# A change to a kernel

A Trainium2 kernel in raw Bass. Each change is traced through the code before it is run; then its result is given, and at the end why.

## The inputs

From the reference program:

~~~python
kernel_name = 'mk_decoder_postln_d1_seqx_r4_e0d5b6'
~~~

The reference program's inputs, by name, type and shape:

~~~text
x: float32 [2, 1024, 256]
ctx_1024: float32 [2, 77, 256]
mask_BxSxS2_ik1: int32 [2, 1024, 77]
L0_attn_Wq: float32 [256, 256]
L0_attn_Wk: float32 [256, 256]
L0_attn_Wv: float32 [256, 256]
L0_xattn_Wq: float32 [256, 256]
L0_xattn_bq: float32 [256]
L0_xattn_Wk: float32 [256, 256]
L0_xattn_bk: float32 [256]
L0_xattn_Wv: float32 [256, 256]
L0_xattn_bv: float32 [256]
L0_xattn_Wo: float32 [256, 256]
L0_xattn_bo: float32 [256]
L0_ffn_Wg: float32 [256, 8]
L0_ffn_bg: float32 [8]
L0_ffn_W1: float32 [8, 256, 512]
L0_ffn_b1: float32 [8, 512]
L0_ffn_W2: float32 [8, 512, 256]
L0_ffn_b2: float32 [8, 256]
L0_ffn_gamma: float32 [256]
L0_ffn_beta: float32 [256]
~~~

## The kernel

This version passes the check below. Parts that the changes do not touch are left out, as marked.

~~~python
from contextlib import ExitStack
import concourse.bass as bass
from concourse import mybir
ALU = mybir.AluOpType
ACT = mybir.ActivationFunctionType
AX_X = mybir.AxisListType.X
F32 = mybir.dt.float32
BF16 = mybir.dt.bfloat16
I32 = mybir.dt.int32
U32 = mybir.dt.uint32
P = 128
B, S, D = 2, 1024, 256
H, HD = 16, 16
SC = 77
NE, F = 8, 512
NT = B * S // P
C2 = D // P
TG = B * S // 512
# ... lines 19 to 31 left out
FAR = 3
HALF = H // 2
VC = -(-HALF * SC // P)
VROWS = [min(P, HALF * SC - c * P) for c in range(VC)]
TURNS = [[(h, c) for c in range(VC - 1)] for h in range(2)] + [[(h, VC - 1) for h in range(2)]]
V_RUNS = []
for _h in range(HALF):
    _s = 0
    while _s < SC:
        _r = _h * SC + _s
        _n = min(SC - _s, P - _r % P)
        V_RUNS.append((_h, _s, _n, _r // P, _r % P))
# ... lines 44 to 55 left out
HT = NT // 2
HB = (2 * S + NE * (P - 1)) // P
XROWS = HB * P
# ... lines 59 to 64 stand in the diff
            return ctx.enter_context(nc.sbuf_tensor(name, shape, dt))
        def sem(name):
            return ctx.enter_context(nc.semaphore(name))
        bank = [ctx.enter_context(nc.psum_tensor(f"bank{i}", [P, 512], F32)) for i in range(4, 8)]
        quad = ctx.enter_context(nc.psum_tensor("quad", [P, 4, 512], F32))
        bank = [quad[:, i, :] for i in range(4)] + [b[:, :] for b in bank]
        scratch = {w: nc.dram_tensor(f"{w}_parts", (2 * B, 3, HD, 2 * GH * S), BF16, kind="Internal").ap()
                   for w in "qk"}
        w1d = nc.dram_tensor("w1_split", (P, NE, 2 * C2 * F), BF16, kind="Internal").ap()
        w2d = nc.dram_tensor("w2_split", (P, NE, 2 * FC * D), BF16, kind="Internal").ap()
        xs = [nc.dram_tensor(f"x_sorted{h}", (XROWS, 2 * D), BF16, kind="Internal").ap() for h in range(2)]
        ys = [nc.dram_tensor(f"y_sorted{h}", (HB * P, D), F32, kind="Internal").ap() for h in range(2)]
        ident = sb("ident", [P, P])
# ... lines 78 to 80 left out
        before = sb("before", [P, P])
        before16 = sb("before16", [P, P], BF16)
        ones16 = sb("ones16", [P, P], BF16)
        wqkv = sb("wqkv", [P, 3, C2, D])
        w_in = {n: wqkv[:, i, :, :] for i, n in enumerate(("wq", "wk", "wv"))}
        w_in.update({n: sb(n, [P, C2, D]) for n in ("cwq", "cwk", "cwv", "cwo")})
        x2T = wqkv[:, 0:2, :, :].rearrange("p a c d -> p (a c d)").rearrange("p (c q) -> p c q", c=C2)
        xres = sb("xres", [P, NT, D])
        attn = sb("attn", [P, 4, 4, 4, GH * HD])
        acc = attn[:, :, :, :, :].rearrange("p a k q c -> p (a k q c)").rearrange("p (n d) -> p n d", d=D)
        xrow = attn[:, :, :, :, :].rearrange("p a k q c -> p (a k q c)").bitcast(BF16).rearrange("p (n d) -> p n d", d=2 * D)
# ... lines 92 to 94 left out
        ctxT = context.enter_context(nc.sbuf_tensor("ctxT", [P, C2, B * SC], F32))
        k2T = context.enter_context(nc.sbuf_tensor("k2T", [P, 2, B * SC], F32))
        v2 = context.enter_context(nc.sbuf_tensor("v2", [SC, B, D], F32))
# ... lines 98 to 106 left out
        rowof = sb("rowof", [P, 2, NT], U32)
# ... lines 108 to 177 left out
        b2 = sb("b2", [P, NE, D])
        loaded = {n: sem(n) for n in ("const_loaded", "soon_loaded", "late_loaded")}
        w_loaded = [sem(f"w_loaded{i}") for i in range(3)]
        xT_loaded = [sem(f"xT_loaded{i}") for i in range(TG)]
# ... lines 182 to 198 left out
        q2_ready, q2_done = sem("q2_ready"), sem("q2_done")
        s2_ready, s2_taken, s2_max, s2_shifted, p2_exp = map(sem, ("s2_ready", "s2_taken", "s2_max", "s2_shifted", "p2_exp"))
        s2_summed, s2_recip, p2_done, p2_turned, pT_done = map(sem, ("s2_summed", "s2_recip", "p2_done", "p2_turned", "pT_done"))
        o2_ready, o2T_done = sem("o2_ready"), sem("o2T_done")
        y2_ready, y2_done = sem("y2_ready"), sem("y2_done")
        x2_done, x2_turned, x2T_done, xrow_done, xlow_done = map(sem, ("x2_done", "x2_turned", "x2T_done", "xrow_done", "xlow_done"))
        logits_ready, gap_done, gap_exp, stat_done, mom_done = map(sem, ("logits_ready", "gap_done", "gap_exp", "stat_done", "mom_done"))
        pool_chain, xb_done = sem("pool_chain"), sem("xb_done")
        last_done = sem("last_done")
        logits_taken, constants_set, constants_done = sem("logits_taken"), sem("constants_set"), sem("constants_done")
        w_fetched = [sem("w1_fetched"), sem("w2_fetched")]
        out_done = sem("out_done")
        w_split, w_loaded_all, b2_loaded = map(sem, ("w_split", "w_loaded_all", "b2_loaded"))
        w_stored = [sem("w1_stored"), sem("w2_stored")]
        zeros_set = sem("zeros_set")
        filled, scattered = [sem(f"filled{h}") for h in range(2)], [sem(f"scattered{h}") for h in range(2)]
        chosen_done, ranks_ready, row_done, tab_done = map(sem, ("chosen_done", "ranks_ready", "row_done", "tab_done"))
# ... lines 216 to 218 left out
        y_ready, y_done = sem("y_ready"), sem("y_done")
        ys_stored = [sem(f"ys_stored{i}") for i in range(YB)]
        yg_loaded = [sem(f"yg_loaded{i}") for i in range(HT)]
# ... lines 222 to 224 left out
        MOMENTS = [o for o in ORDER if o[1] < TG - 1]
        EARLY = [(0, p) for p in range(16)] + [(1, p) for p in range(AHEAD)]
        EARLY = [EARLY[2 * i:2 * i + 2] for i in range(8)] + [[e] for e in EARLY[16:20]] + [EARLY[20:]]
# ... lines 228 to 235 stand in the diff
        MIX, FIRST, LAST, SHOWN = (HB + 6, HB + 8), (HB + 10, HB + 12), (HB + 14, HB + 15), (HB + 17, HB + 18)
        QK_JOBS, V_JOBS = 4 * TG, 2 * TG
        QK_BANK = [4 + n % 2 for n in range(QK_JOBS)]
# ... lines 239 to 242 left out
        def _(sp):
            sp.dma_start(w_in["wq"][:, :, :], t["wqT"].rearrange("(c p) n -> p c n", p=P)).then_inc(w_loaded[0], 16)
            for g in range(TG):
                sp.dma_start(xT[:, :, g * 512:(g + 1) * 512],
                             t["xT"].rearrange("(c p) n -> p c n", p=P)[:, :, g * 512:(g + 1) * 512]).then_inc(xT_loaded[g], 16)
                if g == 0:
                    for i, n in enumerate(("wk", "wv")):
                        sp.dma_start(w_in[n][:, :, :], t[n + "T"].rearrange("(c p) n -> p c n", p=P)).then_inc(w_loaded[i + 1], 16)
                    sp.dma_start(ident[:, :], t["ident"]).then_inc(loaded["const_loaded"], 16)
            def load_late():
                late = [(w_in[n][:, :, :], t[n].rearrange("(c p) n -> p c n", p=P)) for n in ("cwq", "cwo")]
                late += [(before[:, :], t["before"]), (b1[:, :, :], t["b1"].rearrange("e (c p) -> p e c", p=P)),
                         (maski, t["mask"].rearrange("(n p) s -> p n s", p=P)),
                         (xres[:, :, :], t["x"].rearrange("(n p) d -> p n d", p=P))]
                assert len(late) == LATE
                with nc.allow_non_contiguous_dma(reason="the small bias of the experts goes over the partitions"):
                    for dst, src in late:
                        sp.dma_start(dst, src).then_inc(loaded["late_loaded"], 16)
            def store_parts(n):
                g, job = n // 4, n % 4
                w, half, b = "qk"[job // 2], job % 2, g // 2
                sp.wait_ge(parts_done, n + 1)
                for part in range(3):
                    layout = {"q": "d (h j s) -> h j d s", "k": "d (j h s) -> h j d s"}[w]
                    dst = scratch[w][b * 2 + half, part, :, :].rearrange(layout, h=2, s=512)[g % 2]
                    sp.dma_start(dst, parts[:, n % 3, part, :]).then_inc(parts_stored[n % 3], 16)
            def load_group(pair, slot):
                for row, part, n in Q_BLOCKS:
                    src = scratch["q"][bass.ds(pair, 1), part:part + n, :, :].rearrange("o r d (h g s) -> g (o r d) h s", h=2, g=2)[slot]
                    sp.dma_start(qstack[slot][row:row + n * HD, :, :, :].rearrange("p h j s -> p h (j s)"), src).then_inc(stack_loaded[slot], 16)
                for row, part, n in K_BLOCKS:
                    src = scratch["k"][bass.ds(pair, 1), part:part + n, :, :].rearrange("o r d (g s) -> g (o r d) s", g=2)[slot]
                    sp.dma_start(kstack[slot][row:row + n * HD, :, :].rearrange("p j s -> p (j s)"), src).then_inc(stack_loaded[slot], 16)
                sp.dma_start(vslot[slot][:, :, :, :].rearrange("p k j c -> p (k j c)"),
                             v_all[:, bass.ds(pair * 2 + slot, 1), :, :, :].rearrange("p o k j c -> p (o k j c)")).then_inc(vslot_loaded[slot], 16)
            def load_negmax(rows_done, k1):
                slot, half = unit_slot(k1), k1 % 2
                sp.wait_ge(neg_rows, rows_done)
# ... lines 281 to 285 left out
            for i in range(3):
                sp.wait_ge(parts_stored[i], 48 * len(range(i, 8, 3)))
            sp.wait_ge(v_done, 4)
# ... lines 289 to 295 left out
            for i in range(3):
                sp.wait_ge(parts_stored[i], 48 * len(range(i, QK_JOBS, 3)))
            sp.wait_ge(v_done, V_JOBS)
            sp.wait_ge(v2_done, 1)
            sp.wait_ge(v2_zeroed, 1)
            for h, s0, n, c, row in V_RUNS:
                sp.dma_start(vbd[row:row + n, :, :, c, h * HD:(h + 1) * HD].rearrange("p b h d -> p (b h) d"),
                             v2[s0:s0 + n, :, :].rearrange("p b (h d) -> p (b h) d", h=2)[:, :, h * HD:(h + 1) * HD]).then_inc(v2_placed, 16)
            def sp_unit(it, k, last):
# ... lines 305 to 307 left out
                if k % 2 == 1 and not last:
                    sp.wait_ge(probs_used, u * STEPS + (STEPS + PR))
# ... lines 310 to 316 left out
            for k in range(2):
                sp.wait_ge(w_stored[k], NE * 16)
            sp.wait_ge(o_normed, UNITS + 1)
            sp.dma_start(w1[:, :, :, :, :].rearrange("p e h c f -> p (e h c f)"), w1d.rearrange("p e n -> p (e n)")).then_inc(w_loaded_all, 16)
            sp.dma_start(w2[:, :, :, :, :].rearrange("p e h c f -> p (e h c f)"), w2d.rearrange("p e n -> p (e n)")).then_inc(w_loaded_all, 16)
            def load_block(m):
                h, i = m // HB, m % HB
                if i == 0:
                    sp.wait_ge(scattered[h], 16 * 2 * HT)
                if m >= XB:
                    sp.wait_ge(xb_turned, m - XB + 1)
                sp.dma_start(xb[:, m % XB, :], xs[h][i * P:(i + 1) * P, :]).then_inc(xb_loaded[m % XB], 16)
            def store_block(m):
                h, i = m // HB, m % HB
                sp.wait_ge(y_done, m + 1)
                sp.dma_start(ys[h][i * P:(i + 1) * P, :], ysb[:, m % YB, :]).then_inc(ys_stored[m % YB], 16)
            def store_tiles(g, k):
                for n in range(4 * g, 4 * g + 4):
                    if g < TG - 1:
                        sp.wait_ge(out_done, n + 1)
                    else:
# ... lines 338 to 348 stand in the diff
                store_block(m)
                for g in range(2):
# ... lines 351 to 354 left out
            sp.wait_ge(out_stored, 16 * NT)
        @block.tensor
        def _(pe):
            def project(g, between=lambda: None):
                pe.wait_ge(xT_loaded[g], 16)
                for job in range(4):
# ... lines 361 to 367 left out
                    for c in range(C2):
                        between()
                        mm = pe.matmul(bank[QK_BANK[n]], w[:, c, half * P:half * P + P], xT[:, c, g * 512:g * 512 + 512],
                                       start=(c == 0), stop=(c == C2 - 1))
# ... lines 372 to 443 left out
            project(TG - 1, next_pairs)
# ... lines 445 to 450 left out
            def turn_x1(g):
# ... lines 452 to 455 left out
                elif g == 1:
                    pe.wait_ge(o_normed, UNITS + 1)
                elif g > 1:
                    pe.wait_ge(y2_done, g * 4 - 4)
                for c in range(C2):
                    for i in range(4):
                        tr = pe.transpose(bank[X1_BANK[g] + c][:, i * P:i * P + P], x1[:, i, c * P:c * P + P], ident[:, :])
                    tr.then_inc(x1_turned, 1)
            def project_q2(g, half):
                if half == 0:
                    pe.wait_ge(x1T_done, g * 2 + 2)
                for c in range(C2):
                    mm = pe.matmul(bank[Q2_BANK[g] + half], w_in["cwq"][:, c, half * P:half * P + P], x1T[:, c, :], start=(c == 0), stop=(c == C2 - 1))
                mm.then_inc(q2_ready, 1)
            def scores2(n, half):
                g, i = n // 4, n % 4
                if i == 0:
                    pe.wait_ge(q2_done, g * 2 + half + 1)
# ... lines 474 to 479 stand in the diff
                                   start=True, stop=True)
                if half == 1:
                    mm.then_inc(s2_ready, 1)
            def turn_probs(n, between):
                pe.wait_ge(p2_done, n + 1)
                for j, chunks in enumerate(TURNS):
                    m = 3 * n + j
                    if m >= 2:
                        pe.wait_ge(pT_done, m - 1)
                    for k, (half, c) in enumerate(chunks):
                        flat = sc2[:, n % SR, half * HALF:(half + 1) * HALF, :].rearrange("p h s -> p (h s)")
                        tr = pe.transpose(bank[4 + m % 2][0:VROWS[c], k * P:k * P + P], flat[:, c * P:c * P + VROWS[c]], ident[:, :])
                    tr.then_inc(p2_turned, 1)
                    if j:
                        between(j - 1)
            def values2(g):
                pe.wait_ge(pT_done, 12 * g + 12)
# ... lines 497 to 504 stand in the diff
                                       start=(c == 0), stop=(c == VC - 1))
                    mm.then_inc(o2_ready, 1)
            def project_o2(g):
                pe.wait_ge(o2T_done, g * 2 + 2)
                for i in range(4):
                    for c in range(C2):
                        mm = pe.matmul(bank[6 + i // 2][:, (i % 2) * D:(i % 2 + 1) * D], o2T[:, c, i * P:i * P + P], w_in["cwo"][:, c, :],
                                       start=(c == 0), stop=(c == C2 - 1))
# ... lines 513 to 529 stand in the diff
                                       start=(c == 0), stop=(c == C2 - 1))
                mm.then_inc(logits_ready, 1)
            def rank(g):
# ... lines 533 to 539 stand in the diff
                for i in range(4):
                    n = 4 * (g % 2) + i
                    pe.matmul(RANKS[h][:, n, :], before16[:, :], chosen[:, 4 * g + i, :], start=(n == 0), stop=True, skip_group_check=True)
                    later = chosen[:, 4 * g + i:4 * g + i + 1, :].to_broadcast([P, HT - n, NE])
                    mm = pe.matmul(RANKS[h][:, n + 1:HT + 1, :], ones16[:, :], later, start=(n == 0), stop=True, skip_group_check=True)
                mm.then_inc(ranks_ready, 1)
# ... lines 546 to 549 left out
            def turn_out(u):
# ... lines 551 to 553 left out
                for qt in range(4):
                    tr = pe.transpose(bank[7][:, qt * P:qt * P + P], outT[:, qt * P:qt * P + P], ident[:, :])
                tr.then_inc(o_turned, 1)
            def unit(it, k, last):
                u = it * 4 + k
                def ahead(i):
                    if i < STEPS:
                        scores(u, k, i)
                    elif not (last and k == 3):
# ... lines 563 to 579 left out
                for m in range(KT):
# ... lines 581 to 594 left out
                    if last and k == 3:
                        if m == 0:
                            turn_x1(0)
                        elif m == 1:
# ... lines 599 to 601 left out
                        elif m in START2:
# ... lines 603 to 615 left out
            for n in range(NT):
                g, i = n // 4, n % 4
                def next_scores(half):
                    if n + FAR < NT:
                        scores2(n + FAR, half)
                if i == 1 and g < TG - 1:
                    turn_probs(n, lambda k: [project_q2(g + 1, half) for half in range(2)] if k == 0 else None)
                    for half in range(2):
                        next_scores(half)
                else:
# ... lines 626 to 648 stand in the diff
            def hidden(m):
                h, i = m // HB, m % HB
                pe.wait_ge(tab_done, h + 1)
                e = pe.value_load(tab[0:1, h, i:i + 1], min_val=0, max_val=NE - 1)
                if m == 0:
                    pe.wait_ge(w_loaded_all, 32)
                    pe.wait_ge(s2_taken, NT)
                pe.wait_ge(xbT_done, m + 1)
# ... lines 657 to 663 stand in the diff
                        mm = pe.matmul(bank[m % 3][:, fc * P:(fc + 1) * P], w1[:, bass.ds(e, 1), half, c, fc * P:(fc + 1) * P].rearrange("p o f -> p (o f)"),
                                       xbT[:, m % 3, 2 * part + c, :], start=(k == 0), stop=(k == len(terms) - 1))
                mm.then_inc(h_ready, 1)
                return e
            def output(m, e):
# ... lines 669 to 676 stand in the diff
                for k, (a, half, fc) in enumerate(terms):
# ... lines 678 to 699 stand in the diff
            def split(n):
                hi, mid, low = (parts[:, n % 3, i, :] for i in range(3))
                dve.wait_ge(hi_done, n + 1)
# ... lines 703 to 710 left out
            dve.tensor_tensor(v2[:, :, :], bank[7][0:SC, :].rearrange("p (b d) -> p b d", b=B),
                              rows["cbv"][0:SC, :].rearrange("p (o d) -> p o d", o=1).to_broadcast([SC, B, D]), ALU.add).then_inc(v2_done, 1)
# ... lines 713 to 718 left out
            constant(dve.tensor_tensor(upto[:, :, :], iota[:, 0:NE].rearrange("p (o e) -> p o e", o=1).to_broadcast([P, NE, NE]),
                                       iota[:, 0:NE].rearrange("p (e o) -> p e o", o=1).to_broadcast([P, NE, NE]), ALU.is_le))
# ... lines 721 to 750 left out
            def start_moments(lo, hi):
                row = [lnv[:, i, lo:hi] for i in range(8)]
                me, ve, mo, vo = (stats[:, lo:hi, i] for i in (1, 2, 4, 5))
                dve.tensor_tensor(row[T1], ve, vo, ALU.add).then_inc(chain, 1)
                dve.tensor_tensor(row[MEAN], me, mo, ALU.add).then_inc(chain, 1)
                links[0] += 2
                link(dve.tensor_tensor(row[T0], me, mo, ALU.subtract))
                dve.tensor_scalar(row[MEAN], row[MEAN], 0.5, None, ALU.mult).then_inc(chain, 1)
                dve.tensor_tensor(row[T0], row[T0], row[T0], ALU.mult).then_inc(chain, 1)
                links[0] += 2
                link(dve.tensor_scalar(row[T1], row[T1], 1.0 / D, EPS, ALU.mult, ALU.add))
                dve.scalar_tensor_tensor(row[VAR], row[T0], 0.25, row[T1], ALU.mult, ALU.add).then_inc(root_wanted, 1)
            def root_moments(lo, hi):
                row = [lnv[:, i, lo:hi] for i in range(8)]
                roots[0] += 1
                dve.wait_ge(root_done, roots[0])
                link(dve.tensor_tensor(row[T0], row[ROOT], row[ROOT], ALU.mult))
                link(dve.scalar_tensor_tensor(row[T0], row[T0], -0.5, row[VAR], ALU.mult, ALU.mult))
                link(dve.scalar_tensor_tensor(row[RSTD], row[T0], 1.5, row[ROOT], ALU.add, ALU.mult))
            def moments(lo, hi):
                start_moments(lo, hi)
                root_moments(lo, hi)
# ... lines 773 to 795 left out
            def take(n):
                dve.wait_ge(s2_ready, n + 1)
                if n >= SR:
                    dve.wait_ge(p2_turned, 3 * (n - SR) + 3)
                dve.tensor_tensor(sc2[:, n % SR, :, :].rearrange("p (e h) s -> p e h s", e=4),
                                  quad[:, :, 0:4 * SC].rearrange("p e (h s) -> p e h s", s=SC),
                                  cap[:, n:n + 1, :].rearrange("p o (u s) -> p o u s", u=1).to_broadcast([P, 4, 4, SC]),
                                  ALU.min).then_inc(s2_taken, 1)
                dve.wait_ge(s2_taken, n + 1)
# ... lines 805 to 810 left out
            def residual2(g):
                dve.wait_ge(x1b_done, 4 * g + 4)
                for i in range(5):
                    n = 4 * g + i
                    if i < 4:
                        dve.wait_ge(y2_ready, (n | 1) + 1)
                        dve.tensor_tensor(xres[:, n, :], bank[6 + i // 2][:, (i % 2) * D:(i % 2 + 1) * D], xres[:, n, :], ALU.add).then_inc(y2_done, 1)
                    if i:
                        dve.wait_ge(y2_done, n)
                        bn = dve.bn_stats(stats[:, n - 1, :], xres[:, n - 1, :])
                return bn
            def norm_x2(g):
                for n in range(4 * g, 4 * g + 4):
                    dve.tensor_scalar(xres[:, n, :], xres[:, n, :], lnv[:, MEAN, n:n + 1], lnv[:, RSTD, n:n + 1],
                                      ALU.subtract, ALU.mult).then_inc(x2_done, 1)
            def top_two(g):
                tiles = slice(4 * g, 4 * g + 4)
                dve.wait_ge(logits_ready, g + 1)
                dve.tensor_tensor(logits[:, tiles, :], LOGITS[g].rearrange("p (n e) -> p n e", e=NE),
                                  bg[:, :].rearrange("p (o e) -> p o e", o=1).to_broadcast([P, 4, NE]), ALU.add).then_inc(logits_taken, 1)
                dve.wait_ge(logits_taken, g + 1)
                for n in range(4 * g, 4 * g + 4):
                    mx = dve.max(top[:, n, :], logits[:, n, :])
                link(mx)
                for n in range(4 * g, 4 * g + 4):
                    mx = dve.max_index(topi[:, n, :], top[:, n, :], logits[:, n, :])
                link(mx)
                link(dve.tensor_copy(topf[:, tiles, :], topi[:, tiles, :]))
                for j in range(2):
                    pk = dve.tensor_tensor(pick[:, j, tiles, :], iota[:, 0:NE].rearrange("p (o e) -> p o e", o=1).to_broadcast([P, 4, NE]),
                                           topf[:, tiles, j:j + 1].to_broadcast([P, 4, NE]), ALU.is_equal)
                link(pk)
                dve.tensor_tensor(chosen[:, tiles, :], pick[:, 0, tiles, :], pick[:, 1, tiles, :], ALU.add).then_inc(chosen_done, 1)
            def place(h):
                tiles = slice(HT * h, HT * h + HT)
                count, ends, starts = (blocks[:, i, :] for i in range(3))
                total = RANKS[h][:, HT, :]
                dve.wait_ge(ranks_ready, 2 * h + 2)
                link(dve.tensor_tensor(fill[:, :, :], total.rearrange("p (e o) -> p e o", o=1).to_broadcast([P, NE, 8]),
                                       efull[:, :].rearrange("p (o j) -> p o j", o=1).to_broadcast([P, NE, 8]), ALU.is_gt))
                link(dve.tensor_reduce(count, fill[:, :, :], AX_X, ALU.add))
                link(dve.tensor_tensor(fill[:, :, :], upto[:, :, :], count.rearrange("p (o e) -> p o e", o=1).to_broadcast([P, NE, NE]), ALU.mult))
                link(dve.tensor_reduce(ends, fill[:, :, :], AX_X, ALU.add))
                link(dve.tensor_tensor(starts, ends, count, ALU.subtract))
                link(dve.scalar_tensor_tensor(spot[:, :, :], starts.rearrange("p (o e) -> p o e", o=1).to_broadcast([P, HT, NE]), float(P),
                                              RANKS[h][:, 0:HT, :], ALU.mult, ALU.add))
                for j in range(2):
                    ml = dve.tensor_tensor(spots[:, j, :, :], pick[:, j, tiles, :], spot[:, :, :], ALU.mult)
                link(ml)
                link(dve.tensor_reduce(rowf[:, :, tiles], spots[:, :, :, :], AX_X, ALU.add))
                dve.tensor_copy(rowof[:, :, tiles], rowf[:, :, tiles]).then_inc(row_done, 1)
                link(dve.tensor_tensor(past[:, :, :], ends[:, 0:NE - 1].rearrange("p (o e) -> p o e", o=1).to_broadcast([P, HB, NE - 1]),
                                       iota[:, 0:HB].rearrange("p (i o) -> p i o", o=1).to_broadcast([P, HB, NE - 1]), ALU.is_le))
                link(dve.tensor_reduce(table[:, :], past[:, :, :], AX_X, ALU.add))
                dve.tensor_copy(tab[:, h, :], table[:, :]).then_inc(tab_done, 1)
                dve.tensor_tensor(gw[:, tiles, 0], top[:, tiles, 1], top[:, tiles, 0], ALU.subtract).then_inc(gap_done, 1)
            def weigh(h):
                tiles = slice(HT * h, HT * h + HT)
                dve.wait_ge(gap_exp, h + 1)
                link(dve.tensor_scalar(gw[:, tiles, 3], gw[:, tiles, 1], 1.0, None, ALU.add))
                link(dve.reciprocal(gw[:, tiles, 2], gw[:, tiles, 3]))
                link(dve.tensor_tensor(gw[:, tiles, 3], gw[:, tiles, 1], gw[:, tiles, 2], ALU.mult))
            def low_x2(g):
                for n in range(4 * g, 4 * g + 4):
                    dve.wait_ge(xrow_done, n + 1)
                    dve.tensor_tensor(xrow[:, n, D:2 * D], xres[:, n, :], xrow[:, n, 0:D], ALU.subtract).then_inc(xlow_done, 1)
# ... lines 877 to 883 left out
            def keep_y(m):
# ... lines 885 to 887 left out
                if m == 0:
                    dve.wait_ge(b2_loaded, 16)
                if m >= YB:
                    dve.wait_ge(ys_stored[m % YB], 16 * (m // YB))
                dve.tensor_tensor(ysb[:, m % YB, :], bank[Y_BANK[m % 2]][:, 0:D],
                                  b2[:, bass.ds(e, 1), :].rearrange("p o d -> p (o d)"), ALU.add).then_inc(y_done, 1)
            def mix(g):
                h = g // 2
                for n in range(4 * g, 4 * g + 4):
                    dve.wait_ge(yg_loaded[n % HT], 32 * h + 32)
# ... lines 898 to 912 left out
            def unit(it, k, last):
# ... lines 914 to 924 left out
                elif not (last and k == 3):
# ... lines 926 to 937 left out
                if last and k == 2:
# ... lines 939 to 942 left out
                    moments(0, KT)
# ... lines 944 to 950 left out
            for n in range(NT):
# ... lines 952 to 955 left out
                if n == 4:
                    root_moments(KT, NT)
                    norm_x1(2)
                if i == 0 and g:
# ... lines 960 to 965 stand in the diff
                        link(bn)
                        start_moments(KT, NT)
                if i == 3 and g == 1:
                    norm_x1(3)
                if n - 1 in NORM2:
                    j = NORM2.index(n - 1)
                    root_moments(4 * j, 4 * j + 4)
                    norm_x2(j)
                if n in NORM2:
# ... lines 975 to 991 stand in the diff
            def await_moments(k, g):
                if g < TG - 1:
                    dve.wait_ge(mom_done, MOMENTS.index((k, g)) + 1)
                else:
                    dve.wait_ge(stat_done, 4 * ORDER.index((k, g)) + 4)
                    moments(4 * g, 4 * g + 4)
            def first_norm(g):
# ... lines 999 to 1004 left out
                for n in tiles:
                    ins = dve.scalar_tensor_tensor(acc[:, n, :], acc[:, n, :], lnv[:, RSTD, n:n + 1], xres[:, n, :], ALU.mult, ALU.add)
# ... lines 1007 to 1012 left out
                                      ALU.subtract, ALU.mult).then_inc(last_done, 1)
            for m in range(BLOCKS):
# ... lines 1015 to 1026 stand in the diff
                        mix(g)
                    if m == FIRST[g]:
                        first_norm(g)
# ... lines 1030 to 1034 left out
            last_norm(TG - 1)
        @block.scalar
        def _(act):
            def high(n):
# ... lines 1039 to 1041 left out
                act.activation(parts[:, n % 3, 0, :], bank[QK_BANK[n]], ACT.Copy).then_inc(hi_done, 1)
            def keep_values(m):
                act.wait_ge(v_ready, m + 1)
                g, pair = m // 2, m % 2
                for i in range(2):
                    tile = 4 * g + 2 * pair + i
                    b, kt = tile // KT, tile % KT
                    cp = act.activation(v_all[:, b * NG:(b + 1) * NG, kt, :, 0:HD],
                                        bank[V_BANK[m]][:, i * D:(i + 1) * D].rearrange("p (g j d) -> p g j d", g=NG, d=HD), ACT.Copy)
                cp.then_inc(v_done, 1)
            soon = [(w_in[n][:, :, :], t[n].rearrange("(c p) n -> p c n", p=P)) for n in ("cwk", "cwv")]
            soon += [(ctxT[:, :, :], t["ctxT"].rearrange("(c p) n -> p c n", p=P)),
# ... lines 1054 to 1056 left out
                     (bg[:, :], t["bg"].rearrange("(o n) -> o n", o=1).to_broadcast([P, NE]))]
            soon += [(rows[n][:, :], t[n].rearrange("(o n) -> o n", o=1).to_broadcast([P, D])) for n in ("cbv", "cbo", "gamma", "beta")]
# ... lines 1059 to 1081 left out
            def keep_turned(n):
                g, i = n // 4, n % 4
                if i == 0 and g:
                    act.wait_ge(o2_ready, 2 * g)
                for j, chunks in enumerate(TURNS):
                    if j == 2 and i == 1 and g < TG - 1:
# ... lines 1088 to 1093 left out
                    act.activation(dst, bank[4 + m % 2][0:rows_, 0:k * P].rearrange("p (k q) -> p k q", q=P), ACT.Copy).then_inc(pT_done, 1)
            def keep_x1T(g):
                for c in range(C2):
                    act.wait_ge(x1_turned, g * 2 + c + 1)
                    if g:
                        act.wait_ge(q2_ready, g * 2)
                    act.activation(x1T[:, c, :], bank[X1_BANK[g] + c], ACT.Copy).then_inc(x1T_done, 1)
            def keep_q2(g):
                for half in range(2):
                    act.wait_ge(q2_ready, g * 2 + half + 1)
                    if g:
                        act.wait_ge(s2_ready, g * 4)
                    act.activation(q2T[:, half, :], bank[Q2_BANK[g] + half], ACT.Identity, bias=cbq[:, half:half + 1]).then_inc(q2_done, 1)
            def keep_o2(g):
                for half in range(2):
                    act.wait_ge(o2_ready, g * 2 + half + 1)
                    if g:
                        act.wait_ge(y2_ready, g * 4)
                    act.activation(o2T[:, half, :], bank[6 + half], ACT.Copy).then_inc(o2T_done, 1)
            def keep_x2(g):
                if g:
                    act.wait_ge(logits_ready, g)
# ... lines 1116 to 1123 stand in the diff
                    exps(u, k, i)
                    if last and k == 3:
                        if i == 5:
                            keep_x1T(0)
                        elif i == 9:
                            keep_q2(0)
                        elif i == 4 * START2[1] + 5:
                            exp2(0)
                        elif i == 4 * START2[2] + 5:
# ... lines 1133 to 1138 left out
                act.activation(outT[:, :], bank[6], ACT.Copy).then_inc(o_copied, 1)
# ... lines 1140 to 1145 left out
                unit(3, k, True)
            for n in range(NT):
                g, i = n // 4, n % 4
# ... lines 1149 to 1160 stand in the diff
                    act.wait_ge(h_ready, m - 2)
                act.activation(xbT[:, m % 3, :, :], bank[4 + m % 2].bitcast(BF16)[:, 0:4 * P].rearrange("p (c q) -> p c q", q=P), ACT.Copy).then_inc(xbT_done, 1)
            def relu(m):
                h, i = m // HB, m % HB
                act.wait_ge(tab_done, h + 1)
# ... lines 1166 to 1169 left out
                for fc in range(FC):
                    act.activation(hid[:, m % 2, fc, :], bank[m % 3][:, fc * P:(fc + 1) * P], ACT.Relu, bias=b1[:, bass.ds(e, 1), fc]).then_inc(hid_done, 1)
            def exp_gap(h):
                act.wait_ge(gap_done, h + 1)
                act.activation(gw[:, HT * h:HT * h + HT, 1], gw[:, HT * h:HT * h + HT, 0], ACT.Exp).then_inc(gap_exp, 1)
            def finish_tiles(g):
# ... lines 1176 to 1191 stand in the diff
                        finish_tiles(g)
            finish_tiles(2)
        @block.gpsimd
        def _(pool):
# ... lines 1196 to 1210 left out
            pool.tensor_copy(ident16[:, :], ident[:, :]).then_inc(ones_set, 1)
# ... lines 1212 to 1237 left out
            def fill_sorted(h, i):
                lo, hi = i * HB // FILLS, (i + 1) * HB // FILLS
                pool.dma_start(xs[h].rearrange("(p r) c -> p r c", p=P)[:, lo:hi, :],
                               zeros[:, :].bitcast(BF16)[:, 0:2 * D].rearrange("p (o c) -> p o c", o=1).to_broadcast([P, hi - lo, 2 * D])).then_inc(filled[h], 16)
# ... lines 1242 to 1270 left out
            def root(k, lo, hi):
                pool.wait_ge(root_wanted, k)
                pool.tensor_tensor(lnv[:, 5, lo:hi], lnv[:, 1, lo:hi], power[:, lo:hi], ALU.pow).then_inc(root_done, 1)
# ... lines 1274 to 1279 stand in the diff
                pool.wait_ge(s2_max, n + 1)
                sc = sc2[:, n % SR, :, :]
                pool.tensor_tensor(sc, sc, over_heads(max2[:, n % SR, :]), ALU.subtract).then_inc(s2_shifted, 1)
# ... lines 1283 to 1294 left out
            for n in range(NT):
# ... lines 1296 to 1299 left out
                if n + FAR < NT:
                    shift(n + FAR)
                if n == 3:
                    root(2, KT, NT)
                if n in NORM2:
                    j = NORM2.index(n)
# ... lines 1306 to 1318 stand in the diff
                for i in range(HT):
                    n = HT * h + i
                    if h and i % 4 == 0:
                        pool.wait_ge(mixed, i // 4 + 1)
                    for j in range(2):
                        pool.indirect_dma_start(yg[:, i, j, :], None, ys[h], bass.IndirectOffsetOnAxis(ap=rowof[:, j, n:n + 1], axis=0)).then_inc(yg_loaded[i], 16)
            def add_beta(g):
# ... lines 1326 to 1333 stand in the diff
            gather(0)
            links = [0]
# ... lines 1336 to 1339 left out
            def moments(k, g):
                lo, hi = 4 * g, 4 * g + 4
                mean, var, rstd, a, b, root_ = (lnv[:, i, lo:hi] for i in range(6))
                me, ve, mo, vo = (stats[:, lo:hi, i] for i in (1, 2, 4, 5))
                pool.wait_ge(stat_done, 4 * ORDER.index((k, g)) + 4)
                link(pool.tensor_tensor(mean, me, mo, ALU.add))
                link(pool.tensor_tensor(a, me, mo, ALU.subtract))
                link(pool.tensor_tensor(b, ve, vo, ALU.add))
                link(pool.tensor_scalar(mean, mean, 0.5, None, ALU.mult))
                link(pool.tensor_tensor(a, a, a, ALU.mult))
                link(pool.tensor_scalar(b, b, 1.0 / D, EPS, ALU.mult, ALU.add))
                link(pool.tensor_scalar(a, a, 0.25, None, ALU.mult))
                link(pool.tensor_tensor(var, a, b, ALU.add))
                link(pool.tensor_tensor(root_, var, power[:, lo:hi], ALU.pow))
                link(pool.tensor_tensor(a, root_, root_, ALU.mult))
                link(pool.tensor_tensor(a, a, var, ALU.mult))
                link(pool.tensor_scalar(a, a, -0.5, 1.5, ALU.mult, ALU.add))
                rs = pool.tensor_tensor(rstd, a, root_, ALU.mult)
                if k == 0:
                    rs.then_inc(mom_done, 1)
                else:
                    link(rs)
                    link(pool.tensor_tensor(a, mean, rstd, ALU.mult))
                    pool.tensor_scalar(lnv[:, 6, lo:hi], a, -1.0, None, ALU.mult).then_inc(mom_done, 1)
            for k, g in MOMENTS:
                if (k, g) == (0, 2):
                    gather(1)
                if (k, g) == (1, TG - 2):
# ... lines 1368 to 1401 left out
~~~

## The check

Each version is built for the chip and then run in the instruction-level simulator with its race detector on. The run must end, and the outputs must be finite and agree with the reference within bounds. A version can fail by a data race, a semaphore race, a deadlock, NaN or inf, wrong values, a read of memory that it has not written, or a refusal by the build. The simulator fills memory that was never written with NaN and refuses most reads of bytes that still belong to an earlier tile.

## Change 1, to the kernel above

~~~diff
--- before.py
+++ after.py
@@ -59,6 +59,7 @@
 FILLS = 4
 XB, YB = 8, 3
 LEAD = 6
+FREE = 320
 def build(nc, t):
     with ExitStack() as ctx:
         def sb(name, shape, dt=F32):
@@ -228,8 +229,8 @@
         X1_BANK, Q2_BANK = [0, 6, 6, 6], [2, 6, 6, 6]
         DIVIDED = ((1,), (1, 2), (), (1,))
         START2 = (2, 3, 5)
-        LOGITS = [bank[i][:, 0:4 * NE] for i in (0, 1, 2, 3)]
-        RANKS = [bank[3][:, 128 * h:128 * h + (HT + 1) * NE].rearrange("p (n e) -> p n e", e=NE) for h in range(2)]
+        LOGITS = [bank[i][:, c:c + 4 * NE] for i, c in ((0, FREE), (0, FREE), (2, 0), (3, 0))]
+        RANKS = [bank[3][:, c:c + (HT + 1) * NE].rearrange("p (n e) -> p n e", e=NE) for c in (FREE, 128)]
         Y_BANK = (6, 7)
         NORM2 = (5, 8, 12)
         BLOCKS = 2 * HB
@@ -338,11 +339,12 @@
                         sp.wait_ge(last_done, n - (NT - 4) + 1)
                     sp.dma_start(out_v[:, n, :], acc[:, n, :]).then_inc(out_stored, 16)
             out_v = t["out"].rearrange("(n p) d -> p n d", p=P)
-            sp.wait_ge(y2_ready, NT)
-            sp.wait_ge(o2T_done, 2 * TG)
-            sp.dma_start(b2[:, :, :].rearrange("p e d -> p (e d)"), t["b2"].rearrange("(o e) d -> o (e d)", o=1).to_broadcast([P, NE * D])).then_inc(b2_loaded, 16)
+            sp.wait_ge(s2_ready, NT)
+            sp.wait_ge(q2_ready, 2 * TG)
             for m in range(LEAD):
                 load_block(m)
+            sp.wait_ge(o2_ready, 2 * TG)
+            sp.dma_start(b2[:, :, :].rearrange("p e d -> p (e d)"), t["b2"].rearrange("(o e) d -> o (e d)", o=1).to_broadcast([P, NE * D])).then_inc(b2_loaded, 16)
             for m in range(BLOCKS):
                 if m + LEAD < BLOCKS:
                     load_block(m + LEAD)
@@ -474,6 +476,14 @@
                 if half == 0:
                     if n:
                         pe.wait_ge(s2_taken, n)
+                    if n in (10, 14):
+                        logits2((n - 10) // 4)
+                    elif n == 11:
+                        pe.wait_ge(logits_taken, 1)
+                    elif n == NT - 1:
+                        pe.wait_ge(logits_taken, 2)
+                        rank(0)
+                        rank(1)
                 for e in (2 * half, 2 * half + 1):
                     mm = pe.matmul(bank[e][:, 0:4 * SC], q2T[:, half, i * P:i * P + P],
                                    kbd[:, g // 2, half, 4 * (e % 2):4 * (e % 2) + 4, :].rearrange("p h s -> p (h s)"),
@@ -497,8 +507,7 @@
                 pe.wait_ge(q2_done, min(2 * g + 4, 2 * TG))
                 if g:
                     pe.wait_ge(y2_done, 4 * g)
-                if g == TG - 1:
-                    pe.wait_ge(x2T_done, 2 * (TG - 1))
+                    pe.wait_ge(x2T_done, 2 * g)
                 for half in range(2):
                     for c in range(VC):
                         mm = pe.matmul(bank[6 + half], vbd[0:VROWS[c], g // 2, half, c, :], pT[0:VROWS[c], half, c, :],
@@ -513,17 +522,27 @@
                     mm.then_inc(y2_ready, 1)
             def turn_x2(g):
                 pe.wait_ge(x2_done, g * 4 + 4)
-                if g:
-                    pe.wait_ge(x2T_done, g * 2)
-                else:
-                    pe.wait_ge(y2_done, 4 * (TG - 1))
+                pe.wait_ge(q2_done, min(2 * g + 6, 2 * TG))
                 for c in range(C2):
                     for i in range(4):
                         tr = pe.transpose(bank[6 + c][:, i * P:i * P + P], xres[:, 4 * g + i, c * P:c * P + P], ident[:, :])
                     tr.then_inc(x2_turned, 1)
+            def turn_last(c):
+                if c == 0:
+                    pe.wait_ge(x2_done, NT)
+                    pe.wait_ge(tab_done, 1)
+                    pe.wait_ge(s2_taken, NT)
+                else:
+                    pe.wait_ge(x2T_done, 2 * TG - 1)
+                for i in range(4):
+                    tr = pe.transpose(bank[3][:, i * P:i * P + P], xres[:, NT - 4 + i, c * P:c * P + P], ident[:, :])
+                tr.then_inc(x2_turned, 1)
             def logits2(g):
                 pe.wait_ge(x2T_done, 2 * g + 2)
-                pe.wait_ge(s2_taken, NT)
+                if g == TG - 2:
+                    pe.wait_ge(s2_taken, NT)
+                elif g:
+                    pe.wait_ge(logits_taken, g)
                 for i in range(4):
                     for c in range(C2):
                         mm = pe.matmul(LOGITS[g][:, i * NE:(i + 1) * NE], x2T[:, c, i * P:(i + 1) * P], wg[:, c, :],
@@ -533,7 +552,6 @@
                 h = g // 2
                 pe.wait_ge(chosen_done, g + 1)
                 if h:
-                    pe.wait_ge(tab_done, h)
                     pe.wait_ge(logits_taken, TG)
                 if g == 0:
                     pe.wait_ge(constants_done, 2)
@@ -626,23 +644,20 @@
                     turn_probs(n, next_scores)
                 if i == 0 and g < TG - 1:
                     turn_x1(g + 1)
-                if g == TG - 1 and i < 3:
-                    turn_x2(i)
-                if g == TG - 1 and i > 0:
-                    logits2(i - 1)
+                if i == 2 and g:
+                    turn_x2(g - 1)
                 if n == NT - 1:
-                    rank(0)
+                    logits2(TG - 2)
+                    break
                 if i == 3:
                     values2(g)
-                    if g == TG - 1:
-                        rank(1)
                     project_o2(g)
             def turn_block(m):
                 pe.wait_ge(xb_loaded[m % XB], 16 * (m // XB) + 16)
                 if m >= 2:
                     pe.wait_ge(xbT_done, m - 1)
                 else:
-                    pe.wait_ge(pT_done, 3 * NT)
+                    pe.wait_ge(pT_done, 3 * NT - 1 + m)
                 for c in range(4):
                     tr = pe.transpose(bank[4 + m % 2].bitcast(BF16)[:, c * P:(c + 1) * P], xb[:, m % XB, c * P:(c + 1) * P], ident16[:, :])
                 tr.then_inc(xb_turned, 1)
@@ -657,7 +672,7 @@
                 if m >= 3:
                     pe.wait_ge(hid_done, FC * (m - 2))
                 else:
-                    pe.wait_ge(logits_taken, m + 1)
+                    pe.wait_ge(logits_taken, max(m + 1, 2))
                 for fc in range(FC):
                     terms = [(half, part, c) for c in range(C2) for half, part in ((0, 0), (0, 1), (1, 0))]
                     for k, (half, part, c) in enumerate(terms):
@@ -669,8 +684,6 @@
                 pe.wait_ge(hl_done, m + 1)
                 if m >= 2:
                     pe.wait_ge(y_done, m - 1)
-                elif m == 1:
-                    pe.wait_ge(x2T_done, C2 * TG)
                 else:
                     pe.wait_ge(y2_done, NT)
                 terms = [(a, half, fc) for fc in range(FC) for a, half in ((hh, 0), (hl, 0), (hh, 1))]
@@ -678,22 +691,25 @@
                     mm = pe.matmul(bank[Y_BANK[m % 2]][:, 0:D], a[:, m % 2, fc, :],
                                    w2[:, bass.ds(e, 1), half, fc, :].rearrange("p o d -> p (o d)"), start=(k == 0), stop=(k == len(terms) - 1))
                 mm.then_inc(y_ready, 1)
-            for m in range(3):
-                turn_block(m)
-            experts = [hidden(0), hidden(1)]
+            turn_block(0)
+            values2(TG - 1)
+            turn_block(1)
+            experts = [hidden(0)]
+            project_o2(TG - 1)
+            turn_block(2)
+            experts.append(hidden(1))
             for m in range(BLOCKS):
                 if m + 3 < BLOCKS:
                     turn_block(m + 3)
                 if m + 2 < BLOCKS:
                     experts.append(hidden(m + 2))
                 output(m, experts.pop(0))
-                if m == 0:
-                    pe.wait_ge(y_done, 1)
-                    turn_x2(TG - 1)
+                if m in (1, 2):
+                    turn_last(m - 1)
+                elif m == 3:
                     logits2(TG - 1)
-                elif m == 1:
+                elif m == 5:
                     rank(2)
-                elif m == 2:
                     rank(3)
         @block.vector
         def _(dve):
@@ -960,6 +976,10 @@
                     bn = residual2(g - 1)
                 if n + FAR < NT:
                     take(n + FAR)
+                if n + FAR in (10, 14):
+                    top_two((n + FAR - 10) // 4)
+                if n == NT - 3:
+                    place(0)
                 if n < 4:
                     bn = add_attention(range(KT + 2 * n, KT + 2 * n + 2))
                     if n == 3:
@@ -975,17 +995,12 @@
                     j = NORM2.index(n)
                     link(bn)
                     start_moments(4 * j, 4 * j + 4)
-                if g == TG - 1 and i > 1:
-                    top_two(i - 2)
-                if g == TG - 1 and i < 3:
-                    low_x2(i)
-            place(0)
+                if i == 3 and g:
+                    low_x2(g - 1)
+            top_two(TG - 2)
             bn = residual2(TG - 1)
             link(bn)
-            moments(NT - 4, NT)
-            norm_x2(TG - 1)
-            top_two(TG - 2)
-            weigh(0)
+            start_moments(NT - 4, NT)
             def group_stats(g):
                 for n in range(4 * g, 4 * g + 4):
                     dve.bn_stats(stats[:, n, :], acc[:, n, :]).then_inc(stat_done, 1)
@@ -1015,12 +1030,17 @@
                 split_hidden(m)
                 if m:
                     keep_y(m - 1)
-                if m == 1:
+                if m == 0:
+                    root_moments(NT - 4, NT)
+                    norm_x2(TG - 1)
+                    weigh(0)
+                elif m == 3:
                     low_x2(TG - 1)
+                elif m == 4:
                     top_two(TG - 1)
-                elif m == 3:
+                elif m == 6:
                     place(1)
-                elif m == 5:
+                elif m == 8:
                     weigh(1)
                 for g in range(2):
                     if m == MIX[g]:
@@ -1116,8 +1136,17 @@
                 for c in range(C2):
                     act.wait_ge(x2_turned, 2 * g + c + 1)
                     act.activation(x2T[:, c, :], bank[6 + c], ACT.Copy).then_inc(x2T_done, 1)
+                keep_high(g)
+            def keep_high(g):
                 for n in range(4 * g, 4 * g + 4):
                     act.activation(xrow[:, n, 0:D], xres[:, n, :], ACT.Copy).then_inc(xrow_done, 1)
+            def keep_last(c):
+                if c == 0:
+                    act.wait_ge(logits_ready, TG - 1)
+                act.wait_ge(x2_turned, 2 * (TG - 1) + c + 1)
+                act.activation(x2T[:, c, :], bank[3], ACT.Copy).then_inc(x2T_done, 1)
+                if c == 1:
+                    keep_high(TG - 1)
             def unit(it, k, last):
                 u = it * 4 + k
                 for i in range(2, STEPS):
@@ -1149,12 +1178,14 @@
                 keep_turned(n)
                 if i == 0 and g < TG - 1:
                     keep_x1T(g + 1)
-                if g == TG - 1 and i < 3:
-                    keep_x2(i)
+                if n == NT - 1:
+                    break
                 if i == 3:
                     keep_o2(g)
                 if n + FAR - 1 < NT:
                     exp2(n + FAR - 1)
+                if i == 2 and g:
+                    keep_x2(g - 1)
             def keep_block(m):
                 act.wait_ge(xb_turned, m + 1)
                 if m >= 3:
@@ -1176,16 +1207,18 @@
                 act.wait_ge(mom_done, MOMENTS.index((1, g)) + 1)
                 for n in range(4 * g, 4 * g + 4):
                     act.activation(acc[:, n, :], acc[:, n, :], ACT.Identity, bias=lnv[:, 6, n:n + 1], scale=lnv[:, 2, n:n + 1]).then_inc(out_done, 1)
+            keep_block(0)
+            keep_o2(TG - 1)
+            keep_block(1)
             exp_gap(0)
-            for m in range(3):
-                keep_block(m)
+            keep_block(2)
             for m in range(BLOCKS):
                 relu(m)
-                if m == 1:
-                    keep_x2(TG - 1)
                 if m + 3 < BLOCKS:
                     keep_block(m + 3)
-                if m == 4:
+                if m in (2, 3):
+                    keep_last(m - 2)
+                elif m == 7:
                     exp_gap(1)
                 for g in range(2):
                     if m == LAST[g]:
@@ -1274,6 +1307,13 @@
             def add_bias2(n):
                 pool.wait_ge(x1_done, n // 4 * 4 + 4)
                 pool.tensor_tensor(xres[:, n, :], x1[:, n % 4, :], rows["cbo"][:, :], ALU.add).then_inc(x1b_done, 1)
+            def scatter(g):
+                h = g // 2
+                pool.wait_ge(row_done, h + 1)
+                for n in range(4 * g, 4 * g + 4):
+                    pool.wait_ge(xlow_done, n + 1)
+                    for j in range(2):
+                        pool.indirect_dma_start(xs[h], bass.IndirectOffsetOnAxis(ap=rowof[:, j, n:n + 1], axis=0), xrow[:, n, :], None).then_inc(scattered[h], 16)
             def over_heads(v):
                 return v.rearrange("p (h o) -> p h o", o=1).to_broadcast([P, H, SC])
             def shift(n):
@@ -1306,13 +1346,8 @@
                     root(3 + j, 4 * j, 4 * j + 4)
                 if n + 4 < NT:
                     add_bias2(n + 4)
-            def scatter(g):
-                h = g // 2
-                pool.wait_ge(row_done, h + 1)
-                for n in range(4 * g, 4 * g + 4):
-                    pool.wait_ge(xlow_done, n + 1)
-                    for j in range(2):
-                        pool.indirect_dma_start(xs[h], bass.IndirectOffsetOnAxis(ap=rowof[:, j, n:n + 1], axis=0), xrow[:, n, :], None).then_inc(scattered[h], 16)
+                if n in (NT - 2, NT - 1):
+                    scatter(n - (NT - 2))
             def gather(h):
                 for i in range(YB):
                     pool.wait_ge(ys_stored[i], 16 * len(range(i, (h + 1) * HB, YB)))
@@ -1326,8 +1361,6 @@
                 pool.wait_ge(mixed, g + 1)
                 pool.tensor_tensor(xres[:, 4 * g:4 * g + 4, :], xres[:, 4 * g:4 * g + 4, :],
                                    rows["beta"][:, :].rearrange("p (o d) -> p o d", o=1).to_broadcast([P, 4, D]), ALU.add).then_inc(xb_done, 1)
-            for g in range(2):
-                scatter(g)
             root(6, NT - 4, NT)
             for g in (2, 3):
                 scatter(g)
~~~

### Trace

1. The diff, in order:
   - `FREE = 320`. `LOGITS` move to bank 0 columns 320..351 (g 0, 1), bank 2 (g 2) and bank 3 (g 3). `RANKS[0]` moves to bank 3 columns 320..391.
   - SP: `xb` loads are gated by `s2_ready`, `q2_ready`; the `b2` load by `o2_ready`.
   - PE: `logits2(0)`, `logits2(1)`, `rank(0)`, `rank(1)` go inside `scores2`. Waits change in `values2`, `turn_x2`, `logits2`, `rank`, `turn_block`, `hidden`, `output`. `turn_last` on bank 3 is new. The last `values2`/`project_o2` mix with the first blocks.
   - DVE: `top_two(0)` to `top_two(2)`, `place(0)`, `low_x2(0)` and `low_x2(1)` move earlier; the last norm is split.
   - ACT: `keep_x2` is earlier, `keep_last` is new.
   - Pool: `scatter(0)` and `scatter(1)` come at n = 14, 15.

2. Constants: NT=16, TG=4, HT=8, HB=23, BLOCKS=46. Scores take `0:4*SC` = 308 columns. Logits end at 352 and ranks at 320+72 = 392, so columns are disjoint and inside 512. The Trainium skill's PSUM page says a first matmul clears accumulate bits over the whole bank but leaves data. Can a score's `start=True` break an open sum? `rank(0)` and `rank(1)` run back to back, with no start in bank 3 between them (`start=(n==0)` only at tile 0). Each logits tile is completed before scores resume. The sums are intact.

3. Bank 0, first trip. `scores2(10, 0)` waits `s2_taken` 10, so take(9) has finished reading; then `logits2(0)`. DVE at n=7 runs take(10), which needs `s2_ready` 11, then `top_two(0)`. Could PE be writing bank 0 during that read? The next writer is `scores2(11)`, held by `logits_taken` 1. For g 1: `scores2(14)`, then take(14) and `top_two(1)` at DVE n=11; `scores2(15)` waits `logits_taken` 2. No overlap.

4. Bank 3. `rank(1)` raises `ranks_ready` to 2 before `scores2(15, 1)` writes bank 3. Does `place(0)` read while it is written? DVE reaches `place(0)` at n=13, after take(15) at n=12 waited `s2_ready` 16. The next PE writer is `turn_last(0)`, which waits `tab_done` 1, raised after the last read of `RANKS[0]`. That suspicion closes on those two waits.

5. Supply of `logits2(0)`. DVE n=5 starts moments, Pool n=5 does root(3), DVE n=6 normalises (`x2_done` 4), PE n=6 turns after scores2(9), ACT n=6 runs `keep_x2(0)` after exp2(8). PE n=7 then finds `x2T_done` 2. Middle: norm at DVE n=9, turn at PE n=10, keep at ACT n=10, `x2T_done` 4 before `scores2(14)` at PE n=11. Last: norm at n=13, turn at n=14, then `logits2(2)` at n=15. `place(0)` ahead of the n=13 norm needs `ranks_ready` 2 from PE n=12. No cycle.

6. Banks 6 and 7. `turn_x2(0)` waits `q2_done` 6, covering project_q2(2) at n=5; `x2_done` 4 implies the y2 reads. `values2(1)` waits `x2T_done` 2. At n=10 the count is 8, and at n=14 also 8. `values2(3)` waits `y2_done` 12, `x2T_done` 6, `pT_done` 48. `project_o2(3)` waits `o2T_done` 8, so ACT has read both banks. `output(0)` and `output(1)` wait `y2_done` 16, and `turn_last` no longer uses these banks. All ordered.

7. Banks 4 and 5. The final probability turns are m=45, 46, 47 on banks 5, 4, 5. `turn_block(0)` on bank 4 waits 47, so turn 46 is copied; `turn_block(1)` waits 48. `3 * NT - 1 + m` matches exactly.

8. Does `turn_block(0)` before `values2(3)` deadlock? It needs `scattered[0]` = 256: 8 tiles × 2 × 16, from Pool n=14, 15. Those need `row_done` 1 (DVE n=13) and `xlow_done` 8 (DVE n=7, 11); `xrow_done` comes from ACT n=6, 10. None needs `y2_ready`. SP loads six blocks before waiting for `o2_ready` 8. ACT runs keep_block(0), keep_o2(3), keep_block(1), matching PE. DVE finishes `top_two(2)` (`logits_ready` 3, PE n=15) before residual2(3). It advances.

9. Hidden banks. `hidden(0)` and `hidden(1)` wait `logits_taken` 2 and follow `s2_taken` 16; `hidden(2)` waits 3, which covers bank 2. Bank 1 carries only scores.

10. The tail, by trips.
    - DVE m=0 roots the sixth moments (Pool root(6)), reaches `x2_done` 16; weigh(0) needs exp_gap(0), placed after keep_block(1).
    - PE m=1: turn_last(0), `x2_turned` 7. ACT m=2: keep_block(5), whose turn at PE m=2 precedes turn_last(1), then keep_last(0).
    - PE m=2: turn_last(1) after `x2T_done` 7. ACT m=3: keep_last(1).
    - PE m=3: logits2(3) after `x2T_done` 8 and `logits_taken` 3. DVE m=3: low_x2(3); m=4: top_two(3).
    - PE m=5: rank(2), rank(3) after `logits_taken` 4. DVE m=6: place(1); ACT m=7: exp_gap(1); DVE m=8: weigh(1).
    - SP asks for `scattered[1]` only at m=17.

    No step awaits a later one.

11. `x2T` overwrites: `keep_x2(1)` waits `logits_ready` 1, `keep_x2(2)` waits 2, `keep_last(0)` waits 3; `keep_last(1)` writes the other half. `xrow` shares bytes with `attn`: `keep_high(0)` at ACT n=6 follows `x2_done`, hence DVE's add_attention at n ≤ 3. The row scatter follows `xlow_done`.

12. DVE's `links`: `bn` from residual2 at n=8 and 12 is linked in the same trip; `bn` of n=4 is linked at n=5. The moved `top_two` (n=7, 11) and `place` (n=13) never stand between. `start_moments(12, 16)` and its root meet only through `root_done` 6.

13. Early SBUF reuse. `xb` may now be loaded, and `xbT` written, while `pT`, `vbd` or `o2T` are in use. The allocations (lines 108 to 177) are left out. The waits name the last reads of `kbd`, `q2T`, `x1T`, and the `b2` load names that of `vbd` and `pT`; nothing printed shows an overlap. The `filled` wait before the first scatter and the increments of `constants_done` are also in left-out lines. `wg` likewise has its load wait outside the print.

14. Weighing: no certain fault appears. The riskiest new access is DVE's read of `RANKS[0]` in bank 3 amid scores; it closes by `dve.wait_ge(s2_ready, n + 1)` in take(15) and PE's `pe.wait_ge(tab_done, 1)`. The residual risk is a race through unseen aliasing of `xb`, `xbT` or `b2`. The forecast is a pass.

Verdict before the run: it passes the check (chance of passing: 75 in 100).

### Result

The version passed the check.

## Why change 1 passed

A near version failed with a data race:

~~~text
PsumBankConflict: PSUM bank conflict (core 0): PE WRITE(quad) and the earlier DVE READ(quad) both use PSUM bank 4, partitions 0-31, and nothing orders them: the earlier instruction is DVE instruction #514 and engine PE is only synchronized with DVE instructions through #512.
Prior Instruction I-12958 : DVE TensorTensor wait:S[logits_ready]>=1 out=[dt.float32@logits_set:[[128, 128], [1, 32]]] in=[dt.float32@quad_set+320:[[2048, 128], [1, 32]], dt.float32@bg_set:[[8, 128], [0, 4], [1, 8]]] op=AluOpType.add  update:S[logits_taken]++1
[cut]
~~~

From that version to this one:

~~~diff
--- before.py
+++ after.py
@@ -479,4 +479,6 @@
                     if n in (10, 14):
                         logits2((n - 10) // 4)
+                    elif n == 11:
+                        pe.wait_ge(logits_taken, 1)
                     elif n == NT - 1:
                         pe.wait_ge(logits_taken, 2)
~~~

The easiest place to break is bank 0, code's `quad[:, 0, :]`, which now holds scores in columns 0..307 and `LOGITS[0]` in 320..351. `logits2(0)` runs inside `scores2(10, 0)`. DVE then runs take(10), which raises `s2_taken` to 11, and only afterwards the add in `top_two(0)` that reads the logits.

The old wait for `scores2(11, 0)` is `pe.wait_ge(s2_taken, n)`, with n = 11. It orders PE behind take(10), not behind the add. The lines `elif n == 11:` and `pe.wait_ge(logits_taken, 1)` close that gap.

The near version lacks exactly these two lines. Its message names the DVE read at `quad_set+320` (instruction #514, updating `logits_taken`) and a PE write of `quad`, with PE synchronized only through #512. The message does not name the PE instruction; it is likely the first score matmul of `scores2(11, 0)`. Its "bank 4" is code bank 0, since `bank4` to `bank7` are allocated before `quad`.

Disjoint columns do not help. The rule is in the Trainium skill's PSUM page and in the message: two engines must be ordered per bank and quadrant. `LOGITS[1]` has the same shape of risk, closed by `pe.wait_ge(logits_taken, 2)` at n = 15. In bank 3, `tab_done` guards `RANKS[0]`.

On a chip. No chip run of this version is shown, and a pass in the simulator leaves that open.

The trace in hindsight. The forecast was right. Step 3 decided it, naming `logits_taken` 1 as the hold on `scores2(11)`.

Step 8 is false: "None needs `y2_ready`". `xrow_done` and `xlow_done` descend from `x2_done`, and residual2(0) and residual2(1) wait on `y2_ready` up to 8. `project_o2` supplies these at PE n = 3 and 7, and at n = 11 the 12 that residual2(2) waits for ahead of `place(0)`, all before `turn_block(0)`, so no cycle follows.

Step 9 is false: "Bank 1 carries only scores". `turn_x1(0)` writes `X1_BANK[0] + c`, so bank 1 too; this precedes `hidden(1)`.

Step 14 ranked `RANKS[0]` riskiest; the near run failed at `LOGITS[0]`.

Step 13 rested on left-out allocations and waits; the pass settles those doubts for the checker only.

To carry over. To carry over, when a second small result is packed into a PSUM bank that another engine's stream reuses, check that each later write to that bank either waits for the reader of the packed columns or is waited for by that reader; a wait for the reader of the old columns is not enough when that reader runs before the reader of the packed columns.
